# A change to a kernel

A Trainium2 kernel in raw Bass. Each change is traced through the code before it is run; then its result is given, and at the end why.

## The inputs

The reference program's inputs, by name, type and shape:

~~~text
x: float32 [2, 1024, 256]
ctx_1024: float32 [2, 77, 256]
L0_xattn_w_q: float32 [256, 256]
L0_xattn_w_k: float32 [256, 256]
L0_xattn_w_v: float32 [256, 256]
L0_xattn_w_o: float32 [256, 256]
L0_ffn_gate_w: float32 [8, 256]
L0_ffn_w1: float32 [8, 256, 256]
L0_ffn_w2: float32 [8, 256, 256]
L0_ffn_w3: float32 [8, 256, 256]
L0_ffn_sw1: float32 [256, 256]
L0_ffn_sw2: float32 [256, 256]
L0_ffn_sw3: float32 [256, 256]
L0_ffn_expert_bias: float32 [8]
~~~

## The kernel

This version passes the check below. Parts that the changes do not touch are left out, as marked.

~~~python
import numpy as np
import concourse.bass as bass
from concourse import mybir
F32 = mybir.dt.float32
F32R = mybir.dt.float32r
BF16 = mybir.dt.bfloat16
I32 = mybir.dt.int32
U32 = mybir.dt.uint32
ALU = mybir.AluOpType
ACT = mybir.ActivationFunctionType
AXX = mybir.AxisListType.X
P = 128
BATCH, SEQ, DIM = 2, 1024, 256
KEYS, HEADS = 77, 16
HD = DIM // HEADS
TOKENS = BATCH * SEQ
TILES = TOKENS // P
TILES_PER_BATCH = SEQ // P
KT = DIM // P
EXPERTS, TOPK = 8, 2
EPS = 1e-5
BANK = 512
HEADS_PER_BANK = 4
BANK_COLS = HEADS_PER_BANK * KEYS
HALF_COLS = HEADS * KEYS // 2
CHUNKS = -(-HEADS * KEYS // P)
WHOLE_CHUNKS, CHUNK_REST = divmod(HEADS * KEYS, P)
PCOLS = CHUNKS * P
VHEADS = 3
VN = CHUNKS * VHEADS
VW = VHEADS * HD
HV = HD + 1
VALUE_SPLIT = 8
SPLIT_FROM, SPLIT_PARTS = 2, (3, 3, 3, 3, 3, 3, 3, 2, 2, 2)
SCATTERS = {9: (0,), 10: (1,), 11: (2,), 12: (3,), 13: (4, 5), 14: (6, 7), 15: (8, 9)}
SHARED_SPLIT = {13: (0, 1), 15: (2, 3)}
SPLIT_BESIDE = {2: 6, 3: 7, 4: 8, 13: 9, 17: 10, 21: 11, 25: 12, 48: 13, 49: 14, 50: 15}
HOME = (2, 3, 0, 1, 4, 5, 2, 3, 4, 5, 2, 3, 4, 5, 2, 3)
UP = 2 * DIM
EW = KT * UP + KT * DIM
REGION = TOKENS + P
EXPERT, SCORE, ID_EVEN, ID_ODD = DIM, DIM + 2, DIM + 4, DIM + 5
ROW = DIM + 6
ROW_BUFS = 8
LIST_BUFS = 4
RESULTS = TOPK * TOKENS
TILES_B = TOPK * TOKENS // P + EXPERTS - 1
PART = 512
PARTS = (EXPERTS + 1) * EW // PART
PART_ORDER = tuple(range(EXPERTS * EW // PART, PARTS)) + tuple(range(EXPERTS * EW // PART))
SHARED_PARTS = EW // PART
STAGES = 4
PIECE = 256
GROUPS = ((0, 4), (4, 4), (8, 2), (10, 2), (12, 2), (14, 2))
PROJECTED = (7, 11, 12, 14, 16, 16)
EARLY = 9
ITEMS = TILES + TILES_B
LAST_EXPERT = EARLY + TILES_B - 1
POOL_SUMS = 4
SUM_GROUPS = ((0, 2), (2, 2), (4, 2), (6, 2), (8, 1), (9, 2), (11, 2), (13, 2), (15, 1))
LOGIT_COL, COUNT_COL = DIM, DIM + 32
RANK_COL, PEAK_COL = DIM, DIM + P
TABLE_LINKS = 13
WARM_UP = 7
TURNED_BANK = (0, 2, 3)
def head_base(c):
    return min(P * c // KEYS, HEADS - VHEADS)
def group_ending(t):
    for g, (first, n) in enumerate(GROUPS):
        if first + n - 1 == t:
            return g
    return None
def placed_in(i):
    for g, (first, n) in enumerate(GROUPS):
        if first + n - 1 + (5 if n == 4 else 4) == i:
            return g
    return None
def group_of(t):
    return max(g for g, (first, _) in enumerate(GROUPS) if first <= t)
def shared_tile(n):
    if n < EARLY:
        return n
    return n - TILES_B if n > LAST_EXPERT else None
def item_of(t):
    return t if t < EARLY else t + TILES_B
def split_beside(n):
    return SPLIT_BESIDE.get(n)
def need(eng, semaphore, value):
    if value > 0:
        eng.wait_ge(semaphore, value)
def live(t):
    return 0 <= t < TILES
def parts_at(i):
    if not 0 <= i - SPLIT_FROM < len(SPLIT_PARTS):
        return []
    done = sum(SPLIT_PARTS[:i - SPLIT_FROM])
    return list(range(done, done + SPLIT_PARTS[i - SPLIT_FROM]))
def cols(n, width=DIM):
    return bass.ds(n * width, width)
def v3(t, a):
    return t.rearrange("p (a b) -> p a b", a=a)
def layer_kernel(nc, x, xt, ctxt, wqt, wkt, wvt, wot, gatet, bias, wffn, out):
    def sb(name, n, dt=F32):
        return nc.alloc_sbuf_tensor(name, [P, n], dt)
    lists = nc.dram_tensor("lists", [EXPERTS * REGION + P, ROW], F32, kind="Internal").ap()
    results = nc.dram_tensor("results", [RESULTS + 2 * P, DIM], F32, kind="Internal").ap()
    resid = sb("resid", TILES * DIM)
    value_rows = nc.dram_tensor("value_rows", [BATCH, HEADS * KEYS, HD], F32, kind="Internal").ap()
# ... lines 109 to 121 left out
    wq, attn, attn_t = attn_both[:, :], attn_both[:, 0:DIM], attn_both[:, DIM:2 * DIM]
# ... lines 123 to 130 left out
    ident = sb("ident", P)
# ... lines 132 to 149 left out
    row_max, row_inv = sb("row_max", P), sb("row_inv", HEADS)
    peak_t, of_head = sb("peak_t", P, F32R), sb("of_head", BANK_COLS, F32R)
# ... lines 152 to 161 left out
    counts, counts_i = sb("counts", EXPERTS), sb("counts_i", EXPERTS, I32)
# ... lines 163 to 182 left out
    psum = nc.alloc_psum_tensor("psum", [P, 8 * BANK], F32)
    bank = [psum[:, n * BANK:(n + 1) * BANK] for n in range(8)]
    o_b, q_b, a_b, r_b = bank[4:8]
# ... lines 186 to 188 left out
    s = {name: nc.alloc_semaphore(name) for name in (
# ... lines 190 to 205 left out
    with nc.Block() as block:
        @block.sync
        def _(sp):
# ... lines 209 to 227 left out
            for n, part in enumerate(PART_ORDER):
                if n == STAGES:
                    sp.dma_start(turned[:, 9:, :], xt_tiles[:, 9:, :]).then_inc(s["xt3_in"], 16)
                    sp.dma_start(resid_tiles[:, 9:, :], x_tiles[:, 9:, :]).then_inc(s["x3_in"], 16)
                need(sp, s["split_lo"], (n - STAGES + 1) * (PART // PIECE))
                sp.dma_start(w_stage[:, cols(n % STAGES, PART)],
                             wffn[:, cols(part, PART)]).then_inc(w_in[n % STAGES], 16)
            sp.wait_ge(s["pads_done"], 4)
            sp.dma_start(lists[EXPERTS * REGION:, :], pad_rows[:, :]).then_inc(s["pad_out"], 16)
            sp.wait_ge(s["counted"], 1)
            for e in range(EXPERTS):
                n_rows = sp.value_load(counts_i[0:1, e:e + 1], min_val=0, max_val=TOKENS)
                sp.dma_start(lists[bass.ds(n_rows + e * REGION, P), :], pad_rows[:, :]).then_inc(s["pad_out"], 16)
            sp.wait_ge(s["table_step"], TABLE_LINKS)
            sp.wait_ge(s["pad_out"], 16 * (EXPERTS + 1))
            for n in range(ROW_BUFS):
                sp.wait_ge(scat[n], 16 * TOPK * (TILES // ROW_BUFS))
            for j in range(TILES_B):
                row = sp.value_load(row_i[0:1, j:j + 1], min_val=0, max_val=EXPERTS * REGION)
                need(sp, s["b_t_ps"], j - LIST_BUFS + 1)
                need(sp, s["b_meta"], j - LIST_BUFS + 1)
                sp.dma_start(list_rows[:, cols(j % LIST_BUFS, ROW)],
# ... lines 250 to 257 left out
            for n, (t, tiles) in enumerate(SUM_GROUPS):
                sp.wait_ge(s["c_sum"], n + 1)
                sp.dma_start(out_tiles[:, t:t + tiles, :], resid_tiles[:, t:t + tiles, :]).then_inc(s["c_out"], 16)
            sp.wait_ge(s["c_out"], 16 * len(SUM_GROUPS))
        @block.gpsimd
        def _(pool):
# ... lines 264 to 298 left out
            def query_scale(t):
                pool.wait_ge(s["ln1_step"], 3 * (t + 1))
                pool.tensor_tensor(rstd1[:, t:t + 1], ve1[:, t:t + 1], minus_half[:, :],
                                   ALU.pow).then_inc(s["rstd1_done"], 1)
            def norm_scale(t):
                pool.wait_ge(s["ln2_step"], 4 * (t + 1))
                pool.tensor_tensor(rstd2[:, t:t + 1], ve2[:, t:t + 1], minus_half[:, :],
                                   ALU.pow).then_inc(s["rstd2_done"], 1)
                pool.wait_ge(s["rstd2_done"], 2 * t + 1)
                pool.tensor_tensor(shift2[:, t:t + 1], minus_mean[:, t:t + 1], rstd2[:, t:t + 1],
                                   ALU.mult).then_inc(s["rstd2_done"], 1)
            def scatter(t):
                slot = t % ROW_BUFS
                pool.wait_ge(s["dest_done"], group_of(t) + 1)
                for k in range(TOPK):
                    n = t * TOPK + k
                    pool.indirect_dma_start(
                        lists, bass.IndirectOffsetOnAxis(ap=dest[:, n:n + 1], axis=0),
                        rows[:, cols(slot, ROW)], None).then_inc(scat[slot], 16)
            def low_part(n):
                pool.wait_ge(s["split_hi"], n + 1)
                for piece in range(PART // PIECE):
                    to = bass.ds(PART_ORDER[n] * PART + piece * PIECE, PIECE)
                    of = bass.ds((n % STAGES) * PART + piece * PIECE, PIECE)
                    pool.tensor_tensor(w_lo[:, to], w_stage[:, of], w_hi[:, to].bitcast(F32),
                                       ALU.subtract).then_inc(s["split_lo"], 1)
            query_scale(0)
            for i in range(TILES):
                if live(i - 2):
                    norm_scale(i - 2)
                parts = parts_at(i)
                for n in parts[:2]:
                    low_part(n)
                if live(i + 1):
                    query_scale(i + 1)
                for n in parts[2:]:
                    low_part(n)
                for t in SCATTERS.get(i, ()):
                    scatter(t)
            norm_scale(TILES - 2)
            scatter(10)
            scatter(11)
            norm_scale(TILES - 1)
            scatter(12)
            scatter(13)
            scatter(14)
            scatter(15)
            for j in range(TILES_B):
                par = j % 2
                pool.wait_ge(s["b_y"], j + 1)
                pool.indirect_dma_start(
                    results, bass.IndirectOffsetOnAxis(ap=place[:, j:j + 1], axis=0),
                    y_rows[:, cols(par)], None).then_inc(b_out[par], 16)
            for g in range(POOL_SUMS):
                t, tiles = SUM_GROUPS[g]
# ... lines 354 to 359 left out
        def _(act):
# ... lines 361 to 364 left out
            act.dma_start(bias_b[:, :], bias.partition_broadcast(P)).then_inc(s["bias_in"], 16)
            def copied(to, source, ready, value, done):
                act.wait_ge(s[ready], value)
                act.activation(to, source, ACT.Copy).then_inc(s[done], 1)
            act.wait_ge(s["k_ps"], 1)
            act.activation(k_raw_hi, r_b[:, 0:2 * BATCH * KEYS], ACT.Copy,
                           scale=float(HD) ** -0.5).then_inc(s["k_high"], 1)
            def peaks(i):
                copied(peak_t[:, :], a_b[:, PEAK_COL:PEAK_COL + P], "peak_ps", i + 1, "peak_out")
            def exponentials(i, g):
                if g == 0:
                    act.wait_ge(s["shifted"], i + 1)
                    act.wait_ge(s["rstd1_done"], i + 1)
                act.activation(v3(probs[:, cols(g, HALF_COLS)], 2),
                               v3(psum[:, 2 * g * BANK:2 * (g + 1) * BANK], 2)[:, :, 0:BANK_COLS],
                               ACT.Exp, scale=rstd1[:, i:i + 1]).then_inc(s["exped"], 1)
            def probs_out(i, g):
                n = min(BANK, PCOLS - BANK * g)
                copied(probs_t[:, BANK * g:BANK * g + n], bank[TURNED_BANK[g]][:, 0:n], "pt_ps", 3 * i + g + 1, "pt_out")
            def high_parts(i):
                for n in parts_at(i):
                    act.wait_ge(w_in[n % STAGES], 16 * (n // STAGES + 1))
                    act.activation(w_hi[:, cols(PART_ORDER[n], PART)], w_stage[:, cols(n % STAGES, PART)],
                                   ACT.Copy).then_inc(s["split_hi"], 1)
            def tokens_t(t):
                copied(x2_t[:, cols(t)], r_b[:, 0:DIM], "t2_ps", t + 1, "t2_out")
            def logits(t):
                g = group_ending(t)
                if g is not None:
                    act.wait_ge(s["gate_ps"], t + 1)
                    n = GROUPS[g][1] * EXPERTS
                    act.activation(th[:, 0:n], r_b[:, LOGIT_COL:LOGIT_COL + n], ACT.Tanh,
                                   scale=0.5).then_inc(s["tanh_g"], 1)
            def normed_rows(t):
                slot = t % ROW_BUFS
                act.wait_ge(s["rstd2_done"], 2 * t + 2)
                need(act, scat[slot], 16 * TOPK * (t // ROW_BUFS))
                act.activation(rows[:, slot * ROW:slot * ROW + DIM], resid[:, cols(t)], ACT.Identity,
                               scale=rstd2[:, t:t + 1], bias=shift2[:, t:t + 1]).then_inc(s["xn2_done"], 1)
            def shared_high(t):
                act.wait_ge(s["t2_out"], t + 1)
                before = [u for u in range(t) if HOME[u] == HOME[t]]
                if before:
                    act.wait_ge(s["b_h_ps"], item_of(before[-1]) + 1)
                elif HOME[t] >= 2:
                    act.wait_ge(s["s_ps"], TILES_PER_BATCH * (HOME[t] // 2))
                act.activation(shared_hi[t], x2_t[:, cols(t)], ACT.Copy).then_inc(s["x2_high"], 1)
            def x_high(j):
                act.wait_ge(s["b_t_ps"], j + 1)
                act.activation(x2_hi[:, cols(j % 2)], q_b[:, 0:DIM], ACT.Copy).then_inc(s["b_x_high"], 1)
            def silu(n):
                act.wait_ge(s["b_h_ps"], n + 1)
                need(act, s["b_hid"], n)
                gates = hidden_b[n % 2][:, 0:DIM]
                if shared_tile(n) is not None:
                    act.activation(act_s[:, :], gates, ACT.Silu).then_inc(s["b_silu"], 1)
                else:
                    j = n - EARLY
                    act.wait_ge(s["b_meta"], j + 1)
                    act.activation(act_s[:, :], gates, ACT.Silu, scale=share[:, j:j + 1]).then_inc(s["b_silu"], 1)
            def step_b(n):
                copied(h_hi[:, :], ht_b[:, 0:DIM], "b_ht_ps", n + 1, "b_h_high")
                if n + 3 < ITEMS and shared_tile(n + 3) is None:
                    x_high(n + 3 - EARLY)
                if n + 2 < ITEMS:
                    silu(n + 2)
                beside = split_beside(n)
                if beside is not None:
                    shared_high(beside)
                if shared_tile(n) is None:
                    j = n - EARLY
                    act.wait_ge(s["b_y_ps"], n + 1)
                    need(act, b_out[j % 2], (j - j % 2) * 8)
                    act.activation(y_rows[:, cols(j % 2)], y_b[:, 0:DIM], ACT.Copy,
                                   scale=share[:, j:j + 1]).then_inc(s["b_y"], 1)
            copied(q_hi[:, :], q_b[:, 0:DIM], "q_ps", 1, "q_high")
            copied(v_raw, o_b[0:KEYS, 0:BATCH * DIM], "v_ps", 1, "v_out")
            act.wait_ge(s["v_out"], 1)
            act.dma_start(value_rows.rearrange("b (h k) d -> k b h d", k=KEYS),
                          v_raw.rearrange("k (b h d) -> k b h d", b=BATCH, d=HD)).then_inc(s["v_stored"], 16)
            for i in range(TILES):
                if live(i - 3):
                    tokens_t(i - 3)
                high_parts(i)
                for t in SHARED_SPLIT.get(i, ()):
                    shared_high(t)
                if live(i - 3):
                    logits(i - 3)
                peaks(i)
                if live(i - 2):
                    normed_rows(i - 2)
                exponentials(i, 0)
                exponentials(i, 1)
                if live(i + 1):
                    copied(q_hi[:, :], q_b[:, 0:DIM], "q_ps", i + 2, "q_high")
                if live(i - 1):
                    copied(attn_t[:, :], a_b[:, 0:DIM], "at_ps", i, "at_out")
                probs_out(i, 0)
                probs_out(i, 1)
                probs_out(i, 2)
            tokens_t(TILES - 3)
            act.activation(silu_table[:, :], silu_table[:, :], ACT.Silu)
            shared_high(4)
            shared_high(5)
            normed_rows(TILES - 2)
            logits(TILES - 3)
            silu(0)
            copied(attn_t[:, :], a_b[:, 0:DIM], "at_ps", TILES, "at_out")
            tokens_t(TILES - 2)
            silu(1)
            copied(h_hi[:, :], ht_b[:, 0:DIM], "b_ht_ps", 1, "b_h_high")
            normed_rows(TILES - 1)
            silu(2)
            tokens_t(TILES - 1)
            logits(TILES - 1)
            copied(h_hi[:, :], ht_b[:, 0:DIM], "b_ht_ps", 2, "b_h_high")
            silu(3)
            for n in range(2, ITEMS):
                step_b(n)
        @block.vector
        def _(dve):
# ... lines 486 to 507 left out
            def stats_mean(t):
                dve.wait_ge(s["ln1_step"], 3 * t + 1)
                dve.bn_aggr(mv1[:, 2 * t:2 * t + 2], stats1[:, :]).then_inc(s["ln1_step"], 1)
            def stats_variance(t):
                dve.wait_ge(s["ln1_step"], 3 * t + 2)
                ts(ve1[:, t:t + 1], mv1[:, 2 * t + 1:2 * t + 2], EPS, None, ALU.add).then_inc(s["ln1_step"], 1)
            def residual(t):
                x1 = resid[:, cols(t)]
                dve.wait_ge(s["o_ps"], t + 1)
                tt(x1, x1, a_b[:, 0:DIM], ALU.add).then_inc(s["x1_done"], 1)
                dve.wait_ge(s["x1_done"], t + 1)
                dve.bn_stats(stats2[:, :], x1).then_inc(s["ln2_step"], 1)
            def residual_mean(t):
                dve.wait_ge(s["ln2_step"], 4 * t + 1)
                dve.bn_aggr(mv2[:, 2 * t:2 * t + 2], stats2[:, :]).then_inc(s["ln2_step"], 1)
            def residual_variance(t):
                dve.wait_ge(s["ln2_step"], 4 * t + 2)
                ts(ve2[:, t:t + 1], mv2[:, 2 * t + 1:2 * t + 2], EPS, None, ALU.add).then_inc(s["ln2_step"], 1)
                ts(minus_mean[:, t:t + 1], mv2[:, 2 * t:2 * t + 1], -1.0, None, ALU.mult).then_inc(s["ln2_step"], 1)
            def divided(t):
                heads = v3(o_b[:, 0:HEADS * HV], HEADS)
                dve.wait_ge(s["pv_ps"], t + 1)
                dve.reciprocal(row_inv[:, :].unsqueeze(2), heads[:, :, HD:HV]).then_inc(s["inv_done"], 1)
                dve.wait_ge(s["inv_done"], t + 1)
                tt(v3(attn[:, :], HEADS), heads[:, :, 0:HD],
                   row_inv[:, :].unsqueeze(2).to_broadcast([P, HEADS, HD]), ALU.mult).then_inc(s["normed"], 1)
            def query_low(t):
                dve.wait_ge(s["q_high"], t + 1)
                tt(q_lo[:, :], q_b[:, 0:DIM], q_hi[:, :].bitcast(F32), ALU.subtract).then_inc(s["q_low"], 1)
            def route_choice(g):
                n, done, w = GROUPS[g][1], links_before[g], GROUPS[g][1] * EXPERTS
                step = s["route_step"]
                dve.wait_ge(s["tanh_g"], g + 1)
                if g == 0:
                    dve.wait_ge(s["bias_in"], 16)
                ts(score[:, 0:w], th[:, 0:w], 0.5, 0.5, ALU.mult, ALU.add).then_inc(step, 1)
                dve.wait_ge(step, done + 1)
                tt(v3(ranked[:, 0:w], n), v3(score[:, 0:w], n),
                   bias_b[:, :].unsqueeze(1).to_broadcast([P, n, EXPERTS]), ALU.add).then_inc(step, 1)
                dve.wait_ge(step, done + 2)
                for u in range(n):
                    dve.max(top8[:, cols(u, EXPERTS)], ranked[:, cols(u, EXPERTS)]).then_inc(step, 1)
                for u in range(n):
                    dve.wait_ge(step, done + 3 + u)
                    dve.max_index(top8_i[:, cols(u, EXPERTS)], top8[:, cols(u, EXPERTS)],
                                  ranked[:, cols(u, EXPERTS)]).then_inc(step, 1)
            def route_masks(g):
                first, n = GROUPS[g]
                slot, done, w = first % ROW_BUFS, links_before[g] + 2 + 2 * n, n * EXPERTS
                meta = rows[:, slot * ROW:(slot + n) * ROW].rearrange("p (t c) -> p t c", t=n)
                hot = onehot[:, 0:2 * w].rearrange("p (t k e) -> p t k e", t=n, k=TOPK)
                step = s["route_step"]
                dve.wait_ge(step, done)
                dve.wait_ge(s["xn2_done"], first + n)
                dve.tensor_copy(v3(chosen[:, 0:n * TOPK], n),
                                v3(top8_i[:, 0:w], n)[:, :, 0:TOPK]).then_inc(step, 1)
                dve.wait_ge(step, done + 1)
                tt(hot, iota_e[:, :].unsqueeze(1).unsqueeze(1).to_broadcast([P, n, TOPK, EXPERTS]),
                   v3(chosen[:, 0:n * TOPK], n).unsqueeze(3).to_broadcast([P, n, TOPK, EXPERTS]),
                   ALU.is_equal).then_inc(step, 1)
                dve.wait_ge(step, done + 2)
                tt(picked[:, 0:2 * w].rearrange("p (t k e) -> p t k e", t=n, k=TOPK), hot,
                   v3(score[:, 0:w], n).unsqueeze(2).to_broadcast([P, n, TOPK, EXPERTS]),
                   ALU.mult).then_inc(step, 1)
                tt(v3(mask[:, first * EXPERTS:first * EXPERTS + w], n), hot[:, :, 0, :], hot[:, :, 1, :],
                   ALU.add).then_inc(step, 1)
                dve.wait_ge(step, done + 4)
                dve.tensor_reduce(meta[:, :, SCORE:SCORE + TOPK],
                                  picked[:, 0:2 * w].rearrange("p (t k e) -> p t k e", t=n, k=TOPK),
                                  axis=AXX, op=ALU.add).then_inc(step, 1)
                with nc.allow_low_precision(reason="counts of at most sixteen are exact in bf16"):
                    dve.tensor_reduce(mask_sum[:, cols(g + 1, EXPERTS)],
                                      mask[:, 0:first * EXPERTS + w].rearrange("p (t e) -> p e t", e=EXPERTS),
                                      axis=AXX, op=ALU.add).then_inc(step, 1)
            def ranks_picked(g):
                first, n = GROUPS[g]
                w = n * EXPERTS
                hot = onehot[:, 0:2 * w].rearrange("p (t k e) -> p t k e", t=n, k=TOPK)
                to = picked_r[:, 0:2 * w].rearrange("p (t k e) -> p t k e", t=n, k=TOPK)
                dve.wait_ge(s["rank_ps"], g + 1)
                tt(to, hot, v3(a_b[:, RANK_COL:RANK_COL + w], n).unsqueeze(2)
                   .to_broadcast([P, n, TOPK, EXPERTS]), ALU.mult).then_inc(s["rank_read"], 1)
            def placed(g):
                first, n = GROUPS[g]
                slot, w = first % ROW_BUFS, n * EXPERTS
                meta = rows[:, slot * ROW:(slot + n) * ROW].rearrange("p (t c) -> p t c", t=n)
                to = picked_r[:, 0:2 * w].rearrange("p (t k e) -> p t k e", t=n, k=TOPK)
                dve.tensor_copy(meta[:, :, EXPERT:EXPERT + TOPK], v3(chosen[:, 0:n * TOPK], n)).then_inc(s["place_step"], 1)
                dve.wait_ge(s["rank_read"], g + 1)
                dve.tensor_reduce(v3(ranks2[:, 0:n * TOPK], n), to, axis=AXX, op=ALU.add).then_inc(s["place_step"], 1)
                dve.tensor_copy(meta[:, :, ID_EVEN:ID_ODD + 1],
                                ids[:, first:first + n].unsqueeze(2).to_broadcast([P, n, 2])).then_inc(s["place_step"], 1)
                dve.wait_ge(s["place_step"], 4 * g + 3)
                stt(dest_f[:, 0:n * TOPK], chosen[:, 0:n * TOPK], float(REGION), ranks2[:, 0:n * TOPK],
                    ALU.mult, ALU.add).then_inc(s["place_step"], 1)
                dve.wait_ge(s["place_step"], 4 * g + 4)
                dve.tensor_copy(dest[:, first * TOPK:(first + n) * TOPK],
                                dest_f[:, 0:n * TOPK]).then_inc(s["dest_done"], 1)
            def shared_low(t):
                dve.wait_ge(s["x2_high"], t + 1)
                tt(shared_lo[t], x2_t[:, cols(t)], shared_hi[t].bitcast(F32),
                   ALU.subtract).then_inc(s["x2_low"], 1)
# ... lines 610 to 613 left out
            ts(v3(of_head[:, :], HEADS_PER_BANK), head_row[:, :].unsqueeze(2)
               .to_broadcast([P, HEADS_PER_BANK, KEYS]), -1.0, None, ALU.mult).then_inc(s["head_rows"], 1)
            dve.wait_ge(s["k_high"], 1)
            stt(k_raw_lo, r_b[:, 0:2 * BATCH * KEYS], float(HD) ** -0.5, k_raw_hi.bitcast(F32),
# ... lines 618 to 623 left out
            keys(0)
            query_low(0)
            stats_first(0)
            stats_mean(0)
            stats_variance(0)
            for i in range(TILES):
                if live(i - 2):
                    residual(i - 2)
                    residual_mean(i - 2)
                    residual_variance(i - 2)
                dve.wait_ge(s["s_ps"], i + 1)
                if i == 0:
                    dve.wait_ge(s["filled"], 17)
                dve.tensor_reduce(v3(row_max[:, :], 4)[:, :, 0:HEADS_PER_BANK], score_view,
                                  axis=AXX, op=ALU.max).then_inc(s["maxed"], 1)
                placing = placed_in(i)
                if placing is not None:
                    ranks_picked(placing)
                if live(i - 1):
                    divided(i - 1)
                if live(i + 1):
                    stats_first(i + 1)
                    query_low(i + 1)
                    stats_mean(i + 1)
                    stats_variance(i + 1)
                if i == 0:
                    dve.wait_ge(s["masked"], 4 + 2 * CHUNKS)
                    values(0)
                if i == 1:
                    keys(1)
                    values(1)
                if placing is not None:
                    placed(placing)
                g = group_ending(i - 4)
                if g is not None and GROUPS[g][1] == 4:
                    route_masks(g)
                g = group_ending(i - 3)
                if g is not None:
                    route_choice(g)
                    if GROUPS[g][1] == 2:
                        route_masks(g)
                for t in SHARED_SPLIT.get(i, ()):
                    shared_low(t)
            def x_low(j):
                par = j % 2
                dve.wait_ge(s["b_x_high"], j + 1)
                tt(x2_lo[:, cols(par)], q_b[:, 0:DIM], x2_hi[:, cols(par)].bitcast(F32),
                   ALU.subtract).then_inc(s["b_x_low"], 1)
            def hidden(n):
                par = n % 2
                dve.wait_ge(s["b_silu"], n + 1)
                need(dve, s["b_ht_ps"], n - 1)
                to, up = hid[:, cols(par)], hidden_b[par][:, DIM:2 * DIM]
                if shared_tile(n) is not None:
                    tt(to, act_s[:, :], up, ALU.mult).then_inc(s["b_hid"], 1)
                else:
                    j = n - EARLY
                    stt(to, up, share[:, j:j + 1], act_s[:, :], ALU.mult, ALU.mult).then_inc(s["b_hid"], 1)
            def h_low(n):
                dve.wait_ge(s["b_h_high"], n + 1)
                tt(h_lo[:, :], ht_b[:, 0:DIM], h_hi[:, :].bitcast(F32), ALU.subtract).then_inc(s["b_h_low"], 1)
            def shared_added(n):
                dve.wait_ge(s["b_y_ps"], n + 1)
                acc = resid[:, cols(shared_tile(n))]
                tt(acc, acc, y_b[:, 0:DIM], ALU.add).then_inc(s["b_added"], 1)
# ... lines 689 to 694 left out
            def my_share(j):
# ... lines 696 to 702 left out
                tt(share[:, j:j + 1], shares[:, 0:1], shares[:, 1:2], ALU.add).then_inc(s["b_meta"], 1)
            def step_b(n):
                h_low(n)
                m = n + 3
                expert = m < ITEMS and shared_tile(m) is None
                if expert:
                    mine(m - EARLY)
                if expert:
                    x_low(m - EARLY)
                    my_share(m - EARLY)
                if n + 2 < ITEMS:
                    hidden(n + 2)
                beside = split_beside(n)
                if beside is not None:
                    shared_low(beside)
                if shared_tile(n) is not None:
                    shared_added(n)
            before_last, last = len(GROUPS) - 2, len(GROUPS) - 1
            residual(TILES - 2)
            residual_mean(TILES - 2)
            residual_variance(TILES - 2)
            divided(TILES - 1)
            shared_low(4)
            shared_low(5)
            hidden(0)
            route_choice(before_last)
            residual(TILES - 1)
            residual_mean(TILES - 1)
            residual_variance(TILES - 1)
            route_masks(before_last)
            h_low(0)
            hidden(1)
            ranks_picked(before_last)
            placed(before_last)
            hidden(2)
            shared_added(0)
            route_choice(last)
            h_low(1)
            route_masks(last)
            shared_added(1)
            hidden(3)
            step_b(2)
            table = s["table_step"]
            dve.wait_ge(s["counts_ps"], 1)
            dve.tensor_copy(counts_i[:, :], r_b[:, COUNT_COL:COUNT_COL + EXPERTS]).then_inc(s["counted"], 1)
            dve.tensor_copy(counts[:, :], r_b[:, COUNT_COL:COUNT_COL + EXPERTS]).then_inc(table, 1)
            ranks_picked(last)
            placed(last)
            dve.wait_ge(table, 1)
            tt(v3(over[:, :], EXPERTS), counts[:, :].unsqueeze(2).to_broadcast([P, EXPERTS, TILES]),
               iota_m[:, :].unsqueeze(1).to_broadcast([P, EXPERTS, TILES]), ALU.is_gt).then_inc(table, 1)
            step_b(3)
            dve.wait_ge(table, 2)
            dve.tensor_reduce(n_tiles[:, :], v3(over[:, :], EXPERTS), axis=AXX, op=ALU.add).then_inc(table, 1)
            dve.wait_ge(table, 3)
# ... lines 758 to 771 left out
            dve.wait_ge(table, 9)
            ts(before_f[:, :], expert_f[:, :], float(REGION), None, ALU.mult).then_inc(table, 1)
            dve.wait_ge(table, 10)
            stt(row_f[:, :], row_f[:, :], float(P), before_f[:, :], ALU.mult, ALU.add).then_inc(table, 1)
            dve.wait_ge(table, 11)
            ts(row_i[:, :], row_f[:, :], float(EXPERTS * REGION), None, ALU.min).then_inc(table, 1)
            ts(column_i[:, :], expert_f[:, :], float(EXPERTS - 1), float(EW), ALU.min, ALU.mult).then_inc(table, 1)
            def summed(g):
                t, tiles = SUM_GROUPS[g]
# ... lines 781 to 798 left out
        def _(pe):
# ... lines 800 to 835 left out
                        q = [v[band, cols(half, P)] for v in (q_hi, q_lo)]
                        k = [v[band, cols(batch * 2 + half, BANK_COLS)] for v in (k_hi, k_lo)]
                        last = product(bank[2 * r + half][:, 0:BANK_COLS], q, k, group=False)
                last.then_inc(s["s_ps"], 1)
            def peaks(t):
                pe.wait_ge(s["maxed"], t + 1)
                pe.transpose(a_b[:, PEAK_COL:PEAK_COL + P], row_max[:, :], ident[:, :]).then_inc(s["peak_ps"], 1)
            def shifted(t):
                pe.wait_ge(s["peak_out"], t + 1)
                if t == 0:
                    pe.wait_ge(s["head_rows"], 2)
                for g in range(4):
                    tile = slice(32 * g, 32 * (g + 1))
                    last = mm(bank[g][:, 0:BANK_COLS], peak_t[tile, :], of_head[tile, :], start=False, stop=True,
                              skip_group_check=True)
                last.then_inc(s["shifted"], 1)
            def probs_transposed(t, lo, hi):
                for c in range(lo, hi):
                    last = pe.transpose(bank[TURNED_BANK[c // 4]][:, cols(c % 4, P)], probs[:, cols(c, P)], ident[:, :])
                    if c % 4 == 3 or c == CHUNKS - 1:
                        last.then_inc(s["pt_ps"], 1)
            def attended(t, lo=0, hi=CHUNKS):
                batch = t // TILES_PER_BATCH
                if t % TILES_PER_BATCH == 0:
                    pe.wait_ge(s["v_done"], (VHEADS + 1) * (batch + 1))
                for c in range(lo, hi):
                    if c % 4 == 0:
                        pe.wait_ge(s["pt_out"], 3 * t + c // 4 + 1)
                    last = mm(o_b[:, head_base(c) * HV:(head_base(c) + VHEADS) * HV],
                              probs_t[:, cols(c, P)], vals[:, cols(batch * CHUNKS + c, VHEADS * HV)],
                              start=c == 0, stop=c == CHUNKS - 1, skip_group_check=True)
                if hi == CHUNKS:
                    last.then_inc(s["pv_ps"], 1)
            def attn_transposed(t):
                pe.wait_ge(s["normed"], t + 1)
                need(pe, s["x1_done"], t)
                transposed(a_b, attn).then_inc(s["at_ps"], 1)
            def projected(t):
                if t == 0:
                    pe.wait_ge(s["wo_in"], 16)
                pe.wait_ge(s["at_out"], t + 1)
                for kt in range(KT):
                    last = mm(a_b[:, 0:DIM], attn_t[:, cols(kt, P)], wo[:, cols(kt)],
                              start=kt == 0, stop=kt == KT - 1)
                last.then_inc(s["o_ps"], 1)
            def normed_transposed(t):
                pe.wait_ge(s["xn2_done"], t + 1)
                g = group_of(t)
                if GROUPS[g][0] == t:
                    need(pe, s["tanh_g"], g)
                slot = t % ROW_BUFS
                transposed(r_b, rows[:, slot * ROW:slot * ROW + DIM]).then_inc(s["t2_ps"], 1)
            def gates(t):
                if t == 0:
                    pe.wait_ge(s["gate_in"], 16)
                pe.wait_ge(s["t2_out"], t + 1)
                a = LOGIT_COL + (t - GROUPS[group_of(t)][0]) * EXPERTS
                for kt in range(KT):
                    last = mm(r_b[:, a:a + EXPERTS], x2_t[:, t * DIM + kt * P:t * DIM + (kt + 1) * P],
                              gate[:, cols(kt, EXPERTS)], start=kt == 0, stop=kt == KT - 1)
                last.then_inc(s["gate_ps"], 1)
            def ranks(g):
                first, n = GROUPS[g]
                pe.wait_ge(s["x1_done"], PROJECTED[g])
                need(pe, s["peak_out"], min(first + n + (5 if n == 4 else 4), TILES))
                w = n * EXPERTS
                pe.wait_ge(s["route_step"], links_before[g] + links_of[g])
                mm(a_b[:, RANK_COL:RANK_COL + w], upper[:, :], mask[:, first * EXPERTS:first * EXPERTS + w],
                   start=True, stop=False)
                if g:
                    mm(v3(a_b[:, RANK_COL:RANK_COL + w], n), ones[:, :],
                       mask_sum[:, cols(g, EXPERTS)].unsqueeze(1).to_broadcast([P, n, EXPERTS]),
                       start=False, stop=False)
                for u in range(n - 1):
                    left = n - 1 - u
                    last = mm(v3(a_b[:, RANK_COL + (u + 1) * EXPERTS:RANK_COL + w], left), ones[:, :],
                              mask[:, cols(first + u, EXPERTS)].unsqueeze(1).to_broadcast([P, left, EXPERTS]),
                              start=False, stop=u == n - 2)
                last.then_inc(s["rank_ps"], 1)
            def counted():
                mm(r_b[:, COUNT_COL:COUNT_COL + EXPERTS], ones[:, :],
                   mask_sum[:, cols(len(GROUPS), EXPERTS)]).then_inc(s["counts_ps"], 1)
            pe.wait_ge(s["filled"], 3)
            for _ in range(WARM_UP):
# ... lines 920 to 933 left out
            queries(0)
            values()
            for i in range(TILES):
                scores(i)
                if live(i - 1):
                    attended(i - 1, 0, VALUE_SPLIT)
                if live(i - 3):
                    gates(i - 3)
                if i == 0:
                    pe.wait_ge(s["masked"], 1)
                    pe.wait_ge(s["filled"], 17)
                peaks(i)
                if live(i - 1):
                    attended(i - 1, VALUE_SPLIT, CHUNKS)
                shifted(i)
                g = placed_in(i)
                if g is not None:
                    ranks(g)
                if live(i + 1):
                    queries(i + 1)
                if live(i - 2):
                    normed_transposed(i - 2)
                pe.wait_ge(s["exped"], 2 * i + 1)
                probs_transposed(i, 0, 4)
                if live(i - 1):
                    attn_transposed(i - 1)
                pe.wait_ge(s["exped"], 2 * i + 2)
                probs_transposed(i, 4, CHUNKS)
                if live(i - 1):
                    projected(i - 1)
            def rows_transposed(j):
                need(pe, s["b_x_low"], j)
                pe.wait_ge(b_in[j % LIST_BUFS], 16 * (j // LIST_BUFS + 1))
                transposed(q_b, list_rows[:, cols(j % LIST_BUFS, ROW)]).then_inc(s["b_t_ps"], 1)
            def first_column(n):
                if shared_tile(n) is not None:
                    return EXPERTS * EW
                j = n - EARLY
                return pe.value_load(column_i[0:1, j:j + 1], min_val=0, max_val=(EXPERTS - 1) * EW)
            def gate_up(n, column):
                t = shared_tile(n)
                if t is None:
                    pe.wait_ge(s["b_x_low"], n - EARLY + 1)
                    x = [v[:, cols((n - EARLY) % 2)] for v in (x2_hi, x2_lo)]
                else:
                    pe.wait_ge(s["x2_low"], t + 1)
                    x = shared_hi[t], shared_lo[t]
                for kt in range(KT):
                    last = product(hidden_b[n % 2], [v[:, cols(kt, P)] for v in x],
                                   [v[:, bass.ds(column + kt * UP, UP)] for v in (w_hi, w_lo)],
                                   start=kt == 0, stop=kt == KT - 1)
                last.then_inc(s["b_h_ps"], 1)
            ahead = [EXPERTS * EW]
            def hidden_transposed(n):
                pe.wait_ge(s["b_hid"], n + 1)
                transposed(ht_b, hid[:, cols(n % 2)]).then_inc(s["b_ht_ps"], 1)
            def down(n, column):
                pe.wait_ge(s["b_h_low"], n + 1)
                for kt in range(KT):
                    last = product(y_b[:, 0:DIM], [v[:, cols(kt, P)] for v in (h_hi, h_lo)],
                                   [v[:, bass.ds(column + KT * UP + kt * DIM, DIM)] for v in (w_hi, w_lo)],
                                   start=kt == 0, stop=kt == KT - 1)
                last.then_inc(s["b_y_ps"], 1)
            def step_b(n):
                hidden_transposed(n)
                if n + 3 < ITEMS and shared_tile(n + 3) is None:
                    if n + 3 == EARLY:
                        pe.wait_ge(s["split_lo"], PARTS * (PART // PIECE))
                        pe.wait_ge(s["table_step"], TABLE_LINKS)
                    rows_transposed(n + 3 - EARLY)
                if n + 2 < ITEMS:
                    gate_up(n + 2, ahead[0])
                column = first_column(n)
                if n + 3 < ITEMS:
                    ahead[0] = first_column(n + 3)
                down(n, column)
            shared = EXPERTS * EW
            pe.wait_ge(s["split_lo"], SHARED_PARTS * (PART // PIECE))
            attended(TILES - 1)
            gates(TILES - 3)
            gate_up(0, shared)
            attn_transposed(TILES - 1)
            normed_transposed(TILES - 2)
            projected(TILES - 1)
            gates(TILES - 2)
            gate_up(1, shared)
            hidden_transposed(0)
            gate_up(2, shared)
            normed_transposed(TILES - 1)
            ranks(len(GROUPS) - 2)
            down(0, shared)
            gates(TILES - 1)
            hidden_transposed(1)
            gate_up(3, shared)
            down(1, shared)
            hidden_transposed(2)
            gate_up(4, shared)
            ranks(len(GROUPS) - 1)
            counted()
            down(2, shared)
            for n in range(3, ITEMS):
                step_b(n)
_OUT = ((BATCH, SEQ, DIM), "float32")
def _partition_first(w_t):
    n = w_t.shape[-1]
    return np.ascontiguousarray(w_t.reshape(KT, P, n).transpose(1, 0, 2).reshape(P, KT * n))
def kernel(**inputs):
    import concourse.bacc as bacc
# ... lines 1042 to 1050 left out
    shared = expert(a["ffn_sw1"], a["ffn_sw3"], a["ffn_sw2"])
# ... lines 1052 to 1064 left out
    args = [nc.dram_tensor(n, v.shape, mybir.dt.from_np(v.dtype), kind="ExternalInput").ap()
            for n, v in arrays.items()]
    out = nc.dram_tensor("out_x", (TOKENS, DIM), mybir.dt.from_np(np.dtype(_OUT[1])), kind="ExternalOutput").ap()
# ... lines 1068 to 1071 left out
~~~

## The check

Each version is built for the chip and then run in the instruction-level simulator with its race detector on. The run must end, and the outputs must be finite and agree with the reference within bounds. A version can fail by a data race, a semaphore race, a deadlock, NaN or inf, wrong values, a read of memory that it has not written, or a refusal by the build. The simulator fills memory that was never written with NaN and refuses most reads of bytes that still belong to an earlier tile.

## Change 1, to the kernel above

~~~diff
--- before.py
+++ after.py
@@ -32,8 +32,8 @@
 HV = HD + 1
 VALUE_SPLIT = 8
 SPLIT_FROM, SPLIT_PARTS = 2, (3, 3, 3, 3, 3, 3, 3, 2, 2, 2)
-SCATTERS = {9: (0,), 10: (1,), 11: (2,), 12: (3,), 13: (4, 5), 14: (6, 7), 15: (8, 9)}
-SHARED_SPLIT = {13: (0, 1), 15: (2, 3)}
+SCATTERS = {10: (0,), 11: (1,), 12: (2, 3), 14: (4, 5), 15: (6, 7)}
+SHARED_SPLIT = {12: (0, 1), 14: (2, 3)}
 SPLIT_BESIDE = {2: 6, 3: 7, 4: 8, 13: 9, 17: 10, 21: 11, 25: 12, 48: 13, 49: 14, 50: 15}
 HOME = (2, 3, 0, 1, 4, 5, 2, 3, 4, 5, 2, 3, 4, 5, 2, 3)
 UP = 2 * DIM
@@ -52,14 +52,14 @@
 STAGES = 4
 PIECE = 256
 GROUPS = ((0, 4), (4, 4), (8, 2), (10, 2), (12, 2), (14, 2))
-PROJECTED = (7, 11, 12, 14, 16, 16)
+PROJECTED = (8, 12, 14, 15, 16, 16)
 EARLY = 9
 ITEMS = TILES + TILES_B
 LAST_EXPERT = EARLY + TILES_B - 1
 POOL_SUMS = 4
 SUM_GROUPS = ((0, 2), (2, 2), (4, 2), (6, 2), (8, 1), (9, 2), (11, 2), (13, 2), (15, 1))
 LOGIT_COL, COUNT_COL = DIM, DIM + 32
-RANK_COL, PEAK_COL = DIM, DIM + P
+RANK_COL, PEAK_COL = DIM, DIM
 TABLE_LINKS = 13
 WARM_UP = 7
 TURNED_BANK = (0, 2, 3)
@@ -70,11 +70,7 @@
         if first + n - 1 == t:
             return g
     return None
-def placed_in(i):
-    for g, (first, n) in enumerate(GROUPS):
-        if first + n - 1 + (5 if n == 4 else 4) == i:
-            return g
-    return None
+CHOICE, MASKS, PLACES = 4, 5, 6
 def group_of(t):
     return max(g for g, (first, _) in enumerate(GROUPS) if first <= t)
 def shared_tile(n):
@@ -236,7 +232,7 @@
             sp.dma_start(lists[EXPERTS * REGION:, :], pad_rows[:, :]).then_inc(s["pad_out"], 16)
             sp.wait_ge(s["counted"], 1)
             for e in range(EXPERTS):
-                n_rows = sp.value_load(counts_i[0:1, e:e + 1], min_val=0, max_val=TOKENS)
+                n_rows = sp.value_load(counts_i[0:1, e:e + 1])
                 sp.dma_start(lists[bass.ds(n_rows + e * REGION, P), :], pad_rows[:, :]).then_inc(s["pad_out"], 16)
             sp.wait_ge(s["table_step"], TABLE_LINKS)
             sp.wait_ge(s["pad_out"], 16 * (EXPERTS + 1))
@@ -324,21 +320,23 @@
                                        ALU.subtract).then_inc(s["split_lo"], 1)
             query_scale(0)
             for i in range(TILES):
-                if live(i - 2):
-                    norm_scale(i - 2)
+                for t in SCATTERS.get(i, ()):
+                    scatter(t)
                 parts = parts_at(i)
                 for n in parts[:2]:
                     low_part(n)
+                if live(i - 2):
+                    norm_scale(i - 2)
                 if live(i + 1):
                     query_scale(i + 1)
                 for n in parts[2:]:
                     low_part(n)
-                for t in SCATTERS.get(i, ()):
-                    scatter(t)
+            scatter(8)
             norm_scale(TILES - 2)
+            scatter(9)
             scatter(10)
+            norm_scale(TILES - 1)
             scatter(11)
-            norm_scale(TILES - 1)
             scatter(12)
             scatter(13)
             scatter(14)
@@ -370,7 +368,7 @@
             act.activation(k_raw_hi, r_b[:, 0:2 * BATCH * KEYS], ACT.Copy,
                            scale=float(HD) ** -0.5).then_inc(s["k_high"], 1)
             def peaks(i):
-                copied(peak_t[:, :], a_b[:, PEAK_COL:PEAK_COL + P], "peak_ps", i + 1, "peak_out")
+                copied(peak_t[:, :], q_b[:, PEAK_COL:PEAK_COL + P], "peak_ps", i + 1, "peak_out")
             def exponentials(i, g):
                 if g == 0:
                     act.wait_ge(s["shifted"], i + 1)
@@ -381,8 +379,8 @@
             def probs_out(i, g):
                 n = min(BANK, PCOLS - BANK * g)
                 copied(probs_t[:, BANK * g:BANK * g + n], bank[TURNED_BANK[g]][:, 0:n], "pt_ps", 3 * i + g + 1, "pt_out")
-            def high_parts(i):
-                for n in parts_at(i):
+            def high_parts(parts):
+                for n in parts:
                     act.wait_ge(w_in[n % STAGES], 16 * (n // STAGES + 1))
                     act.activation(w_hi[:, cols(PART_ORDER[n], PART)], w_stage[:, cols(n % STAGES, PART)],
                                    ACT.Copy).then_inc(s["split_hi"], 1)
@@ -444,32 +442,35 @@
                           v_raw.rearrange("k (b h d) -> k b h d", b=BATCH, d=HD)).then_inc(s["v_stored"], 16)
             for i in range(TILES):
                 if live(i - 3):
-                    tokens_t(i - 3)
-                high_parts(i)
+                    normed_rows(i - 3)
+                if live(i - 4):
+                    tokens_t(i - 4)
+                high_parts(parts_at(i)[:2])
                 for t in SHARED_SPLIT.get(i, ()):
                     shared_high(t)
-                if live(i - 3):
-                    logits(i - 3)
                 peaks(i)
-                if live(i - 2):
-                    normed_rows(i - 2)
+                high_parts(parts_at(i)[2:])
                 exponentials(i, 0)
                 exponentials(i, 1)
                 if live(i + 1):
                     copied(q_hi[:, :], q_b[:, 0:DIM], "q_ps", i + 2, "q_high")
+                if live(i - 4):
+                    logits(i - 4)
                 if live(i - 1):
                     copied(attn_t[:, :], a_b[:, 0:DIM], "at_ps", i, "at_out")
                 probs_out(i, 0)
                 probs_out(i, 1)
                 probs_out(i, 2)
-            tokens_t(TILES - 3)
+            tokens_t(TILES - 4)
+            normed_rows(TILES - 3)
             act.activation(silu_table[:, :], silu_table[:, :], ACT.Silu)
             shared_high(4)
             shared_high(5)
+            tokens_t(TILES - 3)
+            silu(0)
             normed_rows(TILES - 2)
+            copied(attn_t[:, :], a_b[:, 0:DIM], "at_ps", TILES, "at_out")
             logits(TILES - 3)
-            silu(0)
-            copied(attn_t[:, :], a_b[:, 0:DIM], "at_ps", TILES, "at_out")
             tokens_t(TILES - 2)
             silu(1)
             copied(h_hi[:, :], ht_b[:, 0:DIM], "b_ht_ps", 1, "b_h_high")
@@ -627,22 +628,26 @@
             stats_mean(0)
             stats_variance(0)
             for i in range(TILES):
-                if live(i - 2):
-                    residual(i - 2)
-                    residual_mean(i - 2)
-                    residual_variance(i - 2)
                 dve.wait_ge(s["s_ps"], i + 1)
                 if i == 0:
                     dve.wait_ge(s["filled"], 17)
                 dve.tensor_reduce(v3(row_max[:, :], 4)[:, :, 0:HEADS_PER_BANK], score_view,
                                   axis=AXX, op=ALU.max).then_inc(s["maxed"], 1)
-                placing = placed_in(i)
+                if live(i - 2):
+                    residual(i - 2)
+                    residual_mean(i - 2)
+                    residual_variance(i - 2)
+                placing = group_ending(i - PLACES)
                 if placing is not None:
                     ranks_picked(placing)
                 if live(i - 1):
                     divided(i - 1)
                 if live(i + 1):
                     stats_first(i + 1)
+                g = group_ending(i - MASKS)
+                if g is not None:
+                    route_masks(g)
+                if live(i + 1):
                     query_low(i + 1)
                     stats_mean(i + 1)
                     stats_variance(i + 1)
@@ -654,14 +659,9 @@
                     values(1)
                 if placing is not None:
                     placed(placing)
-                g = group_ending(i - 4)
-                if g is not None and GROUPS[g][1] == 4:
-                    route_masks(g)
-                g = group_ending(i - 3)
+                g = group_ending(i - CHOICE)
                 if g is not None:
                     route_choice(g)
-                    if GROUPS[g][1] == 2:
-                        route_masks(g)
                 for t in SHARED_SPLIT.get(i, ()):
                     shared_low(t)
             def x_low(j):
@@ -717,11 +717,14 @@
                     shared_low(beside)
                 if shared_tile(n) is not None:
                     shared_added(n)
-            before_last, last = len(GROUPS) - 2, len(GROUPS) - 1
+            before, before_last, last = range(len(GROUPS) - 3, len(GROUPS))
             residual(TILES - 2)
             residual_mean(TILES - 2)
             residual_variance(TILES - 2)
+            route_masks(before)
             divided(TILES - 1)
+            ranks_picked(before)
+            placed(before)
             shared_low(4)
             shared_low(5)
             hidden(0)
@@ -735,19 +738,19 @@
             ranks_picked(before_last)
             placed(before_last)
             hidden(2)
+            route_choice(last)
             shared_added(0)
-            route_choice(last)
             h_low(1)
             route_masks(last)
-            shared_added(1)
-            hidden(3)
-            step_b(2)
             table = s["table_step"]
             dve.wait_ge(s["counts_ps"], 1)
             dve.tensor_copy(counts_i[:, :], r_b[:, COUNT_COL:COUNT_COL + EXPERTS]).then_inc(s["counted"], 1)
             dve.tensor_copy(counts[:, :], r_b[:, COUNT_COL:COUNT_COL + EXPERTS]).then_inc(table, 1)
             ranks_picked(last)
             placed(last)
+            shared_added(1)
+            hidden(3)
+            step_b(2)
             dve.wait_ge(table, 1)
             tt(v3(over[:, :], EXPERTS), counts[:, :].unsqueeze(2).to_broadcast([P, EXPERTS, TILES]),
                iota_m[:, :].unsqueeze(1).to_broadcast([P, EXPERTS, TILES]), ALU.is_gt).then_inc(table, 1)
@@ -839,7 +842,7 @@
                 last.then_inc(s["s_ps"], 1)
             def peaks(t):
                 pe.wait_ge(s["maxed"], t + 1)
-                pe.transpose(a_b[:, PEAK_COL:PEAK_COL + P], row_max[:, :], ident[:, :]).then_inc(s["peak_ps"], 1)
+                pe.transpose(q_b[:, PEAK_COL:PEAK_COL + P], row_max[:, :], ident[:, :]).then_inc(s["peak_ps"], 1)
             def shifted(t):
                 pe.wait_ge(s["peak_out"], t + 1)
                 if t == 0:
@@ -897,7 +900,6 @@
             def ranks(g):
                 first, n = GROUPS[g]
                 pe.wait_ge(s["x1_done"], PROJECTED[g])
-                need(pe, s["peak_out"], min(first + n + (5 if n == 4 else 4), TILES))
                 w = n * EXPERTS
                 pe.wait_ge(s["route_step"], links_before[g] + links_of[g])
                 mm(a_b[:, RANK_COL:RANK_COL + w], upper[:, :], mask[:, first * EXPERTS:first * EXPERTS + w],
@@ -937,8 +939,6 @@
                 scores(i)
                 if live(i - 1):
                     attended(i - 1, 0, VALUE_SPLIT)
-                if live(i - 3):
-                    gates(i - 3)
                 if i == 0:
                     pe.wait_ge(s["masked"], 1)
                     pe.wait_ge(s["filled"], 17)
@@ -946,19 +946,21 @@
                 if live(i - 1):
                     attended(i - 1, VALUE_SPLIT, CHUNKS)
                 shifted(i)
-                g = placed_in(i)
+                g = group_ending(i - PLACES)
                 if g is not None:
                     ranks(g)
                 if live(i + 1):
                     queries(i + 1)
-                if live(i - 2):
-                    normed_transposed(i - 2)
+                if live(i - 4):
+                    gates(i - 4)
                 pe.wait_ge(s["exped"], 2 * i + 1)
                 probs_transposed(i, 0, 4)
                 if live(i - 1):
                     attn_transposed(i - 1)
                 pe.wait_ge(s["exped"], 2 * i + 2)
                 probs_transposed(i, 4, CHUNKS)
+                if live(i - 3):
+                    normed_transposed(i - 3)
                 if live(i - 1):
                     projected(i - 1)
             def rows_transposed(j):
@@ -1010,13 +1012,16 @@
             shared = EXPERTS * EW
             pe.wait_ge(s["split_lo"], SHARED_PARTS * (PART // PIECE))
             attended(TILES - 1)
-            gates(TILES - 3)
+            gates(TILES - 4)
+            ranks(len(GROUPS) - 3)
+            normed_transposed(TILES - 3)
             gate_up(0, shared)
             attn_transposed(TILES - 1)
+            gates(TILES - 3)
+            projected(TILES - 1)
             normed_transposed(TILES - 2)
-            projected(TILES - 1)
+            gate_up(1, shared)
             gates(TILES - 2)
-            gate_up(1, shared)
             hidden_transposed(0)
             gate_up(2, shared)
             normed_transposed(TILES - 1)
@@ -1026,10 +1031,10 @@
             hidden_transposed(1)
             gate_up(3, shared)
             down(1, shared)
+            ranks(len(GROUPS) - 1)
+            counted()
             hidden_transposed(2)
             gate_up(4, shared)
-            ranks(len(GROUPS) - 1)
-            counted()
             down(2, shared)
             for n in range(3, ITEMS):
                 step_b(n)
~~~

### Trace

1. The diff, in order.
 - `SCATTERS`, `SHARED_SPLIT`: trips for Pool scatters and the x2 splits.
 - `PROJECTED`: the `x1_done` counts in `ranks`.
 - `PEAK_COL` becomes DIM; `peaks` on PE and ACT moves from `a_b` to `q_b`.
 - `placed_in` goes; `CHOICE, MASKS, PLACES = 4, 5, 6` replace it.
 - SP: `value_load` of `counts_i` loses its bounds.
 - Pool: scatters go first in a trip and `norm_scale` follows two low parts; the tail is reordered.
 - ACT: `normed_rows(i-3)`, `tokens_t(i-4)`, `logits(i-4)`, `high_parts` in two halves; new tail.
 - DVE: maximum before residual, masks in their own trip; the tail gains masks, `ranks_picked` and `placed` of group 3, and the counts move up.
 - PE: `ranks` loses its `peak_out` wait; `gates(i-4)`, `normed_transposed(i-3)`; the tail gains `ranks(3)` and moves the last ranks.

2. `q_b` as home of the peaks: can two engines meet in that bank? Columns 256 to 383 fit in 512. PE's `shifted(i)` waits `peak_out` i+1 before `queries(i+1)` is issued, so ACT's peak read is over. `query_low(i+1)` waits `q_high`, so the ACT and DVE reads are serial. The next peak write is `peaks(i+1)`, which waits `maxed` i+2. DVE issues that maximum after `query_low(i+1)`, but DVE's program order is queue order; VectorE is strict FIFO, and a matching wait may also lie in the cut part of `scores`. Nothing printed breaks here.

3. `a_b` inside the loop: the users are `attn_transposed`, the ACT copy, `projected`, `residual`, `ranks` and `ranks_picked`. Group 0 ends at tile 3 and places at trip 9. There `ranks(0)` waits `x1_done` 8, which covers `residual(7)`, and `projected(7)` was the last projection, in trip 8. Group 1 at trip 13 waits 12, and group 2 at trip 15 waits 14: i-1 each time. The removed `peak_out` wait covered peaks in `a_b`, which have left. On DVE, `ranks_picked(placing)` precedes `divided(i-1)`, and PE's `attn_transposed(i-1)` waits `normed` i. So the next PE write of `a_b` comes after the rank read in all three trips.

4. Routing order: choice at trips 7, 11, 13, 15 and masks at 8, 12, 14 and after the loop. Group 2's choice at 13 follows `placed(1)` in the same trip, and its masks at 14 overwrite `chosen` after that. `route_step` therefore still counts group by group. `xn2_done` for masks(1) at trip 12 must be 8; `normed_rows(7)` runs at ACT trip 10.

5. Can the row buffers block? `normed_rows(8)` at ACT trip 11 needs scatter(0), issued at Pool trip 10 once `dest_done` is 1, from DVE trip 9. `normed_rows(11)` at 14 needs scatter(3) at 12; `normed_rows(12)` at 15 needs scatter(4) at 14, after `placed(1)` at 13. `norm_scale(12)` is in Pool trip 14, so `rstd2_done` 26 arrives too. No cycle.

6. Weight parts: in trip 3 ACT needs parts 3, 4, 5; loads 4 and 5 need low parts 0 and 1, both in Pool trip 2's first half. In trip 9, parts 21 and 22 need 17 and 18; Pool does 17 in trip 7 and 18 in trip 8. The sum of parts is 27, equal to 9*1536/512. This drains.

7. `r_b`: `gates(i-4)` waits `t2_out` i-3, so the ACT read of the transpose is over before `normed_transposed(i-3)` writes. At a group's first tile PE waits `tanh_g`; tile 4 at trip 7 waits 1, raised by `logits(3)` in ACT trip 7 after `gates(3)`, issued earlier on PE. Tile 12 at trip 15 waits 4, raised by `logits(11)` in the same trip.

8. Shared splits: `shared_high(0)` at trip 12 waits `t2_out` 1 and `s_ps` 8, both past. Tiles 2 and 3 at trip 14 have homes 0 and 1 with no wait; where those homes lie is in lines left out, so no finding rests on them.

9. The tail on PE: `attended(15)`, `gates(12)`, `ranks(3)`, `normed_transposed(13)`, `gate_up(0)`, `attn_transposed(15)`. On DVE: `residual(14)`, its statistics, `route_masks(3)`, `divided(15)`, `ranks_picked(3)`, `placed(3)`. `ranks(3)` waits `x1_done` 15 and the mask links, both met before `divided(15)`.
 Question: what keeps `attn_transposed(15)`, which writes `a_b` columns 0 to 255, behind the DVE read of `a_b` columns 256 to 271 in `ranks_picked(3)`? Its waits are `pe.wait_ge(s["normed"], t + 1)`, that is 16, and `need(pe, s["x1_done"], t)`, that is 15. `normed` 16 is raised by `divided(15)`, and here `divided` comes before `ranks_picked(3)`, the reverse of the loop's order. `x1_done` 15 is raised still earlier.

10. Can another instruction ahead on PE close that gap? `normed_transposed(13)` waits `xn2_done` 14, from `normed_rows(13)`: this needs `rstd2_done` 28 and scatter(5), hence `norm_scale(13)` and `dest_done` 2. None comes after `ranks_picked(3)`, whose own product is `rank_read` 4 and then `dest_done` 4. `gate_up(0)` waits `x2_low` 1, long reached. No PE wait names `rank_read` in the printed lines. The helper `transposed` is cut, yet it receives only a bank and a source, with no tile number for a wait.
 So the PE write and the DVE read are unordered in one bank over all partitions. The Trainium skill's PSUM page says that any two engines meeting in one bank and quadrant collide, disjoint columns included, and that guarding goes by bank. `gate_up(0)` merely makes a delay between them.

11. Remaining tail: `ranks(4)` waits `x1_done` 16, after `ranks_picked(3)` in DVE order. `ranks(5)` waits the links of masks(5), after `ranks_picked(4)`; both are covered. `counted()` follows the masks of group 5, hence `logits(15)`, so `r_b` is free. `down(2)` waits `b_h_low` 3, which DVE raises after `shared_added(1)`, so `y_b` is safe.

12. Deadlock in the tail: ACT's `tokens_t(13)` needs `normed_transposed(13)`, after `ranks(3)`, which DVE feeds before any wait on PE beyond `o_ps` 15. `silu(0)` follows `gate_up(0)`; the attention copy follows `attn_transposed(15)`; `gates(13)` needs `t2_out` 14, already done by then. Pool's scatter(10) waits `dest_done` 4 from `placed(3)`, before `residual(15)`. It drains.

13. `value_load` without bounds: the true counts keep `lists` in range; how the builder treats unbounded registers is not printed.

14. Weighing: the other steps found no fault, apart from cut lines. The open pair found is `ranks_picked(3)` reading `a_b` against `attn_transposed(15)` writing it, released by `divided(15)` one step too early. No printed semaphore orders it, so a detector working by ordering should report it in that bank; only a detector needing actual overlap could let the delay of `gate_up(0)` hide it. The forecast is a PSUM bank race.

Verdict before the run: it fails with a data race (chance of passing: 17 in 100).

### Result

The version failed with a data race.

~~~text
PsumBankConflict: PSUM bank conflict (core 0): PE WRITE(psum) and the earlier DVE READ(psum) both use PSUM bank 6, partitions 0-31, and nothing orders them: the earlier instruction is DVE instruction #286 and engine PE is only synchronized with DVE instructions through #285.
Prior Instruction I-2838 : DVE TensorTensor wait:S[rank_ps]>=4 out=[dt.float32@picked_r_set:[[64, 128], [1, 32]]] in=[dt.float32@onehot_set:[[64, 128], [1, 32]], dt.float32@psum_set+3328:[[4096, 128], [8, 2], [0, 2], [1, 8]]] op=AluOpType.mult  update:S[rank_read]++1
Current Instruction I-4753 :  PE Matmult wait:S[x1_done]>=15 out=[dt.float32@psum_set+3072:[[4096, 128], [1, 128]]] in=[dt.float32@ident_set:[[128, 128], [1, 128]], dt.float32@attn_both_set:[[512, 128], [1, 128]]] start_tensor_calc=True stop_tensor_calc=True is_transpose=True tile_size=(128, 128) tile_position=(0, 0) 
~~~

## Trying a fix

Steps 9 and 10 found this fault. The DVE `TensorTensor` I-2838, waiting `rank_ps` 4, is `ranks_picked(3)`, DVE #286; the PE transpose I-4753, waiting `x1_done` 15, is `attn_transposed(15)`. Bank 6 is `a_b`, and `normed` 16 orders PE only through #285. The pick has to precede `divided(TILES - 1)`, as in the loop.

~~~diff
--- before.py
+++ after.py
@@ -723,6 +723,6 @@
             residual_variance(TILES - 2)
             route_masks(before)
+            ranks_picked(before)
             divided(TILES - 1)
-            ranks_picked(before)
             placed(before)
             shared_low(4)
~~~

`normed` 16 now comes from a DVE instruction after the rank read, so it covers that read before PE overwrites the bank. The new wait for `rank_ps` 4 cannot close a cycle: `ranks(3)` stands before `attn_transposed(15)` and needs only `residual(14)` and `route_masks(3)`, both earlier on DVE. No count changes. The later `ranks_picked` calls are already ordered. The remaining risk is a second fault in the reordered tail or in aliases on lines left out. Chance of passing: 82 in 100.

The patched version passed the check.

The run confirms that picking before dividing orders the pair; the patched version was not run on a chip. The forecast says that the pick "has to precede" `divided(TILES - 1)`; a PE wait for `rank_read` 4 before `attn_transposed(TILES - 1)` would order the pair too. This cures the fault, but `divided(TILES - 1)` now waits behind `rank_ps` 4, so it can no longer overlap `ranks(3)`. The forecast says that `ranks(3)` "needs only" two DVE steps; on PE it also stands behind `attended(TILES - 1)` and `gates(TILES - 4)`, which wait for `pt_out` and `t2_out`. That closes no cycle.

## Why change 1 failed

The rule comes from the Trainium skill's PSUM page: two engines in one bank and quadrant need an order, even on disjoint columns. Before the change group 3 was placed in trip 15, where `ranks_picked(placing)` preceded `divided(i-1)`, so `normed` covered the read. A chip is exposed too: by the skill an overlap raises `PSUM_COLLISION`, and the reader mostly gets wrong data. Whether `gate_up(0, shared)` would usually delay PE past the read is not run.

The trace in hindsight. The forecast was right, by the right cause; steps 9 and 10 decided it.

The result settles step 10's doubt that the cut helper `transposed` might hold a wait, and step 14's doubt that the delay of `gate_up(0)` might hide the pair: the check went by order. Step 8 left homes 0 and 1 to lines left out, step 2 named a possible further wait in the cut part of `scores`, and step 13 left the unbounded load open. The patched version keeps all three changes, so the check has no objection to them there.

To carry over. When a change moves a PSUM read after the instruction whose semaphore releases the bank's next writer, recheck that writer's wait: the old semaphore no longer covers the moved read, even on other columns of the bank.
